# A change to a kernel

A Trainium2 kernel in raw Bass. Each change is traced through the code before it is run; then its result is given, and at the end why.

## The inputs

From the reference program:

~~~python
kernel_name = 'mk_recurrent_d1_jaxref_r8_1667d9'
~~~

The reference program's inputs, by name, type and shape:

~~~text
L0_attn_hidden_states: float32 [2, 1024, 256]
L0_attn_in_proj_w: float32 [1344, 256]
L0_attn_conv_w: float32 [768, 4]
L0_attn_conv_b: float32 [768]
L0_attn_dt_bias: float32 [64]
L0_attn_A_log: float32 [64]
L0_attn_D: float32 [64]
L0_attn_norm_w: float32 [512]
L0_attn_out_proj_w: float32 [256, 512]
L0_ffn_router_w: float32 [256, 8]
L0_ffn_gate_w: float32 [8, 256, 512]
L0_ffn_up_w: float32 [8, 256, 512]
L0_ffn_down_w: float32 [8, 512, 256]
~~~

## The kernel

This version passes the check below. Parts that the changes do not touch are left out, as marked.

~~~python
from contextlib import ExitStack
import concourse.bass as bass
import numpy as np
from concourse import mybir
FP32 = mybir.dt.float32
I32 = mybir.dt.int32
U32 = mybir.dt.uint32
ALU = mybir.AluOpType
ACT = mybir.ActivationFunctionType
AX = mybir.AxisListType
P = 128
BATCH, SEQ, DM = 2, 1024, 256
DIN, HEADS, HD, NST, KC = 512, 64, 8, 128, 4
EXPERTS, DFF = 8, 512
EPS = 1e-5
TOK = BATCH * SEQ
TILES = TOK // P
TB = SEQ // P
GT = 4
GROUPS = TILES // GT
GW = GT * P
QB = TB // GT
DK = DM // P
HB = DIN // P
XB = HB + 2
LEVELS = 7
SUF, NEXT = LEVELS - 1, LEVELS
SLOTS = NEXT + 1
XSLOTS = SUF + 1
KF = DFF // P
NT = TILES + EXPERTS - 1
WE = DK * DFF * 2 + KF * DM
RW = HEADS + EXPERTS
XW = DM + 2
OW = DM + 1
ZW = OW + DM
FXN = 4
RING_A, RING_D = 3, 5
C_ID, C_SUM, C_ONE, C_TRI, C_SHIFT = 0, 1, SLOTS + 1, SLOTS + 2, SLOTS + 3
C_MASK = C_SHIFT + 1
C_REACH = C_MASK + LEVELS - 1
N_CONST = C_REACH + 4
V_BIAS, V_ALOG, V_D = 0, HEADS, 2 * HEADS
LOG1P_DEGREE = 8
FACTORS = LOG1P_DEGREE // 2
# ... lines 46 to 59 left out
def log1p_factors():
    cheb = np.polynomial.chebyshev.Chebyshev.interpolate(
        lambda u: np.log1p(u) / u, LOG1P_DEGREE, domain=[0, 1])
    lead = cheb.convert(kind=np.polynomial.Polynomial, domain=[0, 1], window=[0, 1]).coef[-1]
    roots = [r for r in cheb.roots() if r.imag > 0]
    assert len(roots) == FACTORS and lead > 0
    return [(s ** 0.5, -s ** 0.5 * r.real, s * r.imag ** 2)
            for r, s in zip(roots, [lead] + [1.0] * (FACTORS - 1))]
BLOCKS = HB + XB
CUT = [0, 2, 5, 8]
CHUNKS = {"rank": (1, 0), "conv": (0, 1), "flush": (0, 0), "pair": (3, 0), "head": (1, 1), "norm": (0, 0),
          "mid": (0, 5), "turn": (2, 0), "tail": (1, 0)}
ORDER = [*range(HB, BLOCKS), *range(HB)]
# ... lines 73 to 91 left out
def schedule():
    first = [("conv", 0, i) for i in ORDER]
    steps = first[:3] + [("rank", 0, 0)] + first[3:] + [("flush", 0, ORDER[-1]), ("pair", 0, 0), ("head", 0, 0),
                                                        ("turn", 0, 0)]
    for b in range(BATCH):
        steps += steps_of(b * TB, b == BATCH - 1)
    out, place, a, d = [], {}, 3 * GROUPS, 0
    for kind, t, i in steps:
        place[kind, t, i] = (a, d)
        out.append((kind, t, i, a, d))
        a, d = a + CHUNKS[kind][0], d + CHUNKS[kind][1]
    return out, place, a, d
def mixer_moe_kernel(nc, x_in, w_main, w_dr, conv_c, head_v, norm_c, w_out, w_gate, w_up, w_down,
                     consts, out):
    STEPS, AT, A_END, D_END = schedule()
    FIRST = STEPS.index(("pair", 0, 0, *AT["pair", 0, 0]))
    A_P1 = 3 * GROUPS
    FACTOR = [tuple(float(v) for v in f) for f in log1p_factors()]
    x_dram = x_in.rearrange("(t p) d -> p t d", p=P)
    xs_dram = nc.dram_tensor("x_by_expert", [NT * P, XW], FP32).ap()
    z_dram = nc.dram_tensor("final_rows", [TOK + 2, DM], FP32).ap()
    o_dram = nc.dram_tensor("mixer_rows", [TOK + 2, ZW], FP32).ap()
    xs_tiles = xs_dram.rearrange("(t p) d -> p t d", p=P)
    o_tiles = o_dram[0:TOK, :].rearrange("(t p) d -> p t d", p=P)
    with ExitStack() as ctx:
        def sb(name, cols, dt=FP32):
            return ctx.enter_context(nc.sbuf_tensor(name, [P, cols], dt))
        def sem(name):
            return ctx.enter_context(nc.semaphore(name))
        CONST = sb("CONST", N_CONST * P)[:, :].rearrange("p (m t) -> p m t", m=N_CONST)
        W_MAIN = sb("W_MAIN", DK * 2 * (DIN + P))[:, :].rearrange("p (k n) -> p k n", k=DK)
        W_DR = sb("W_DR", DK * RW)[:, :].rearrange("p (k n) -> p k n", k=DK)
        CONVC = sb("CONVC", XB * 5)[:, :].rearrange("p (b j) -> p b j", j=5)
        HEADV = sb("HEADV", 3 * HEADS)
        DPART = sb("DPART", 1)
        NORMC = sb("NORMC", HB)
        W_OUT = sb("W_OUT", HB * DM)[:, :].rearrange("p (b n) -> p b n", b=HB)
        DT = sb("DT", TILES * HEADS)
        DA = sb("DA", TILES * HEADS)
        PROB = sb("PROB", TILES)
        POS = sb("POS", TILES, U32)
        EXPERT_OF = sb("EXPERT_OF", NT + 1, I32)
        MHALF = sb("MHALF", TILES)
        EA = sb("EA", HEADS)
        ZERO = sb("ZERO", XW)[:, :]
        ARENA_COLS = 41740
        ARENA = sb("ARENA", ARENA_COLS)
        EARLY = 4
        WEXP_FLAT = ARENA[:, FXN * XW:FXN * XW + EXPERTS * WE]
        WEXP = WEXP_FLAT.rearrange("p (e c) -> p e c", e=EXPERTS)
        place = [0]
        def part(cols):
            at = place[0]
            place[0] += cols
            assert place[0] <= ARENA_COLS, place[0]
            return ARENA[:, at:at + cols]
        XNT = part(DK * TOK).rearrange("p (k t) -> p k t", k=DK)
        HIST = part(XB * (KC - 1)).rearrange("p (b j) -> p b j", b=XB)
        CARRY = part(XB * (KC - 1)).rearrange("p (b j) -> p b j", b=XB)
        CTERM = part(XB * (KC - 1)).rearrange("p (b j) -> p b j", b=XB)
        XBC, GATE = [], []
        for _ in range(2):
# ... lines 154 to 158 left out
        XS = [part(XSLOTS * DIN).rearrange("p (l c) -> p l c", l=XSLOTS) for _ in range(2)]
        E = part(SLOTS * P).rearrange("p (l c h) -> p l c h", l=SLOTS, c=2)
        ETOT = [part(P).rearrange("p (c h) -> p c h", c=2) for _ in range(2)]
        E2 = [part(XSLOTS * HEADS).rearrange("p (l h) -> p l h", l=XSLOTS) for _ in range(2)]
        GM = [part((LEVELS - 1) * P).rearrange("p (l t) -> p l t", l=LEVELS - 1) for _ in range(2)]
        GD = [part(2) for _ in range(2)]
        GJUNK = part(2 * P)
        W0 = [part(P) for _ in range(2)]
        W1 = [part(P) for _ in range(2)]
        ET = [part(DIN) for _ in range(2)]
        ETN = [part(P) for _ in range(2)]
        ETS = [part(P) for _ in range(2)]
        DAR = [part(4 * HEADS).rearrange("p (c r h) -> p c r h", c=2, r=2) for _ in range(2)]
        Y = [part(DIN).rearrange("p (b t) -> p b t", b=HB) for _ in range(2)]
        PR = part(DIN // 2)
        HG = [part(DIN).rearrange("p (b t) -> p b t", b=HB) for _ in range(2)]
        SQ = [part(DIN).rearrange("p (b t) -> p b t", b=HB) for _ in range(2)]
        S = part(DIN)
        S1 = part(DIN)
        BT = [part(P) for _ in range(2)]
        XT = [part(DIN) for _ in range(2)]
        O = [part(OW) for _ in range(2)]
        ZERO1 = part(XW)
        SPP = part(GT * HEADS)
        SPQ = part(FACTORS * GT * HEADS).rearrange("p (f c) -> p f c", f=FACTORS)
        SPB = part(FACTORS)
        place[0] = conv_end
        X = part(TILES * XW).rearrange("p (t d) -> p t d", d=XW)
        XN = X
        XNS = [part(GT * DM).rearrange("p (c d) -> p c d", c=GT) for _ in range(2)]
        XTS = [part(GT * DM).rearrange("p (c k t) -> p c k t", c=GT, k=DK) for _ in range(2)]
        STATS = part(TILES * 6).rearrange("p (t s) -> p t s", t=TILES)
        MV = part(TILES * 2).rearrange("p (t s) -> p t s", t=TILES)
        VE = part(TILES)
        RS = part(TILES)
        DTR = part(TILES * RW)
        TE = TILES * EXPERTS
        SIG, R1, R2, HOT, RANK, TOTS = (part(TE) for _ in range(6))
        CUM = [part(TE), part(TE)]
        IOTA, IOTAF = part(EXPERTS), part(EXPERTS)
        IOTAT, IOTATF = part(NT * EXPERTS), part(NT * EXPERTS)
        FIRST_OF = part(TILES)
        CNTI, CNTS = part(EXPERTS).bitcast(I32), part(EXPERTS).bitcast(I32)
        CNTF, BASE128 = part(EXPERTS), part(EXPERTS)
        ENDS = [part(EXPERTS), part(EXPERTS)]
        LE = part(NT * EXPERTS)
        EXF = part(NT)
        POSF = part(TILES)
        IOTAK = part(TILES)
        place[0] = 0
        FX = [part(XW) for _ in range(FXN)]
        place[0] = FXN * XW + EXPERTS * WE
        FXT = [part(DM).rearrange("p (k t) -> p k t", k=DK) for _ in range(2)]
        FT = [part(DFF) for _ in range(2)]
        FG = [part(DFF) for _ in range(2)]
        FH = [part(DFF) for _ in range(2)]
        FHT = [part(DFF).rearrange("p (k t) -> p k t", k=KF) for _ in range(2)]
        TZ = [part(DM) for _ in range(2)]
        FY = [part(DM) for _ in range(2)]
        TOKENS = part(NT).bitcast(U32)
        ZG = [part(ZW) for _ in range(FXN)]
        RV = [part(1) for _ in range(FXN)]
        RN = [part(1) for _ in range(FXN)]
        GATED = [part(DM) for _ in range(2)]
        PROD = [part(DM) for _ in range(2)]
        BANKS = [ctx.enter_context(nc.psum_tensor(f"BANK{i}", [P, 512], FP32)) for i in range(RING_A + RING_D)]
        BA, BD = BANKS[:RING_A], BANKS[RING_A:]
        def sems(names):
            return [sem(n) for n in names.split()]
        a_written, a_moved, d_written, d_moved = sems("a_written a_moved d_written d_moved")
# ... lines 229 to 240 left out
        gd_ready, w0_ready, w1_ready, hg_ready, sq_made, p_chain, y_chain = sems(
            "gd_ready w0_ready w1_ready hg_ready sq_made p_chain y_chain")
        o_stored = sems("o_stored0 o_stored1")
        expert_loaded = [sem(f"expert_loaded{e}") for e in range(EXPERTS)]
        experts_in = sem("experts_in")
        fx_loaded = [sem(f"fx_loaded{i}") for i in range(FXN)]
        fxt_full, fxt_ready, fg_full, fu_full, ft_ready, fa_ready, fh_ready, fht_full, fht_ready, fy_full = sems(
            "fxt_full fxt_ready fg_full fu_full ft_ready fa_ready fh_ready fht_full fht_ready fy_full")
        tz_ready, fy_ready, token_kept, prod_made, z_made = sems("tz_ready fy_ready token_kept prod_made z_made")
        rows_made, rn_var, rn_ready, z_stored = sems("rows_made rn_var rn_ready z_stored")
        zg_loaded = [sem(f"zg_loaded{i}") for i in range(FXN)]
        z_scattered = sems("z_scattered0 z_scattered1")
        block = ctx.enter_context(nc.Block())
        SP_OPS = FACTORS + 1
        def ident():
            return CONST[:, C_ID, :]
        def odd(ap, lev):
            m = 1 << lev
            if len(ap.shape) == 2:
                return ap.rearrange("p (q o m) -> p q o m", o=2, m=m)[:, :, 1, :]
            return ap.rearrange("p b (q o m) -> p b q o m", o=2, m=m)[:, :, :, 1, :]
        BX, BG, BU, BH = ([BANKS[i], BANKS[4 + i]] for i in range(4))
        Z_CHUNKS = (LEVELS - 1) // 2
        OFF, NEW = Z_CHUNKS, Z_CHUNKS + 1
        def bank_of_a(n):
            return BA[n % RING_A]
        def bank_of_d(n):
            return BD[n % RING_D]
        def a_of(kind, t, j=0):
            return AT[kind, t, 0][0] + j + 1
        def d_of(kind, t, j=0):
            return AT[kind, t, 0][1] + j + 1
        def conv_of(q, i):
            return AT["conv", q, i][1] + 1
        def before(q, i):
            n = ORDER.index(i)
            return None if n == 0 or (q > 0 and n in CUT) else ORDER[n - 1]
        def nth_acc(q, i):
            return q * XB + i - HB + 1
        def nth_tanh(q, i):
            return q * BLOCKS + ORDER.index(i) + 1
        def cols_of(t):
            return slice((t % GT) * P, (t % GT + 1) * P)
        def heads_of(ap, t, n=1):
            return ap[:, t * HEADS:(t + n) * HEADS]
        def load_expert(e):
            signal = expert_loaded[e]
            nc.sync.dma_start(WEXP[:, e, 0:DK * DFF].rearrange("p (k n) -> p k n", k=DK),
                            w_gate[e].rearrange("(k p) n -> p k n", p=P)).then_inc(signal, 16)
            nc.sync.dma_start(WEXP[:, e, DK * DFF:2 * DK * DFF].rearrange("p (k n) -> p k n", k=DK),
                            w_up[e].rearrange("(k p) n -> p k n", p=P)).then_inc(signal, 16)
            nc.sync.dma_start(WEXP[:, e, 2 * DK * DFF:].rearrange("p (k n) -> p k n", k=KF),
                            w_down[e].rearrange("(k p) n -> p k n", p=P)).then_inc(signal, 16)
        @block.sync
        def _(sp):
            consts_dram = consts.rearrange("p (m t) -> p m t", m=N_CONST)
            for g in range(GROUPS):
                if g == 1:
                    sp.dma_start(CONST[:, 0:C_SUM, :], consts_dram[:, 0:C_SUM, :]).then_inc(ident_in, 16)
                    sp.dma_start(W_DR, w_dr.rearrange("(k p) n -> p k n", p=P)).then_inc(ident_in, 16)
                sp.dma_start(X[:, g * GT:(g + 1) * GT, 0:DM],
                             x_dram[:, g * GT:(g + 1) * GT, :]).then_inc(x_loaded[g], 16)
            sp.dma_start(CONST[:, C_SUM:, :], consts_dram[:, C_SUM:, :]).then_inc(consts_in, 16)
            sp.dma_start(HEADV[:, :], head_v[0:1, :].to_broadcast([P, 3 * HEADS])).then_inc(consts_in, 16)
            for r in range(2):
                sp.dma_start(DPART[r * HEADS:(r + 1) * HEADS, :],
                             head_v[:, V_D:V_D + HEADS].rearrange("o h -> h o")).then_inc(consts_in, 16)
            sp.dma_start(CONVC, conv_c.rearrange("p (b j) -> p b j", j=KC + 1)).then_inc(consts_in, 16)
            sp.dma_start(NORMC[:, :], norm_c).then_inc(consts_in, 16)
            sp.dma_start(W_OUT, w_out.rearrange("(b p) n -> p b n", p=P)).then_inc(consts_in, 16)
            sp.dma_start(W_MAIN, w_main.rearrange("(k p) n -> p k n", p=P)).then_inc(w_loaded, 16)
            sp.wait_ge(zero_made, 1)
            for par, unused in enumerate((ZERO, ZERO1)):
                n = (NT + 1 - par) // 2
                sp.dma_start(xs_tiles[:, par::2, :], unused.unsqueeze(1).to_broadcast([P, n, XW])).then_inc(slots_zeroed, 16)
            sp.dma_start(o_dram[0:TOK, OW:ZW], x_in).then_inc(rows_made, 16)
            sp.dma_start(o_dram[TOK:TOK + 2, 0:OW], ZERO[0:2, 0:OW]).then_inc(rows_made, 16)
            sp.dma_start(o_dram[TOK:TOK + 2, OW:ZW], ZERO[0:2, 0:DM]).then_inc(rows_made, 16)
            for t in range(TILES):
                sp.wait_ge(a_moved, a_of("tail", t))
                sp.dma_start(o_tiles[:, t:t + 1, 0:OW], O[t % 2].unsqueeze(1)).then_inc(o_stored[t % 2], 16)
                if t == TB + GT:
                    sp.wait_ge(hg_ready, TB + GT)
                    sp.wait_ge(scattered, 16 * TILES)
                    for k in range(FXN):
                        sp.dma_start(FX[k].unsqueeze(1), xs_tiles[:, k:k + 1, :]).then_inc(fx_loaded[k], 16)
                    for e in range(EARLY):
                        load_expert(e)
            def count_expert(e):
                sp.wait_ge(expert_loaded[e], 3 * 16)
                sp.sem_inc(experts_in, 1)
            for e in range(EARLY):
                count_expert(e)
            for par in range(2):
                sp.wait_ge(o_stored[par], 16 * (TILES // 2))
            for e in range(EARLY, EXPERTS):
                load_expert(e)
            for e in range(EARLY, EXPERTS):
                count_expert(e)
            def load_x(k, slot):
                sp.wait_ge(fh_ready, k - (FXN - 1))
                sp.dma_start(FX[slot].unsqueeze(1), xs_tiles[:, bass.ds(k, 1), :]).then_inc(fx_loaded[slot], 16)
            with sp.Fori(1, NT // FXN) as i:
                for slot in range(FXN):
                    load_x(i * FXN + slot, slot)
            for k in range(NT // FXN * FXN, NT):
                load_x(k, k % FXN)
            for par in range(2):
                sp.wait_ge(z_scattered[par], 16 * ((NT + 1 - par) // 2))
            rows = TOK // GROUPS
            for g in range(GROUPS):
                sp.dma_start(out[g * rows:(g + 1) * rows, :], z_dram[g * rows:(g + 1) * rows, :]).then_inc(z_stored, 16)
            sp.wait_ge(z_stored, 16 * GROUPS)
        @block.gpsimd
        def _(pool):
# ... lines 356 to 359 left out
            nc.gpsimd.memset(ZERO1[:, DM:DM + 1], float(TOK + 1))
            nc.gpsimd.memset(ZERO1[:, DM + 1:XW], 0.0).then_inc(zero_made, 1)
            nc.gpsimd.memset(MHALF[:, :], -0.5)
            for f in range(FACTORS):
# ... lines 364 to 378 left out
            for t in range(TILES):
                pool.indirect_dma_start(
                    out=xs_dram, out_offset=bass.IndirectOffsetOnAxis(ap=POS[:, t:t + 1], axis=0),
                    in_=XN[:, t, :], in_offset=None).then_inc(scattered, 16)
            pool.wait_ge(scattered, 16 * TILES)
            pool.wait_ge(da_ready, 1)
            def sources(t):
# ... lines 386 to 389 left out
                nc.gpsimd.tensor_tensor(
                    out=E2[par], in0=E[:, 0:XSLOTS, par, :],
                    in1=heads_of(DT, t).unsqueeze(1).to_broadcast([P, XSLOTS, HEADS]), op=ALU.mult).then_inc(e2_ready, 1)
                pool.wait_ge(e2_ready, t + 1)
                pool.wait_ge(a_moved, a_of("head", t))
                for slot in range(XSLOTS):
# ... lines 396 to 398 left out
                    nc.gpsimd.tensor_tensor(
                        out=XS[par][:, slot, :].rearrange("p (a h) -> p a h", a=HD),
                        in0=E2[par][:, slot, :].unsqueeze(1).to_broadcast([P, HD, HEADS]),
                        in1=XT[par].rearrange("p (a h) -> p a h", a=HD), op=ALU.mult).then_inc(x_scaled, 1)
            def pool_step(kind, t, i, a, d):
                par = t % 2
                if kind == "head" and t == 0:
                    sources(0)
                if kind == "mid":
                    q, u = t // GT, t % TB
                    pool.wait_ge(a_moved, a_of("turn", t, 1))
                    if t > 1:
                        pool.wait_ge(hg_ready, t - 1)
                    nc.gpsimd.tensor_tensor(
                        out=Y[par], in0=XBC[q % 2][:, 0:HB, cols_of(t)],
                        in1=ETS[par].unsqueeze(1).to_broadcast([P, HB, P]), op=ALU.mult).then_inc(y0_ready, 1)
                    if t > 0:
                        pool.wait_ge(d_moved, d_of("mid", t - 1, NEW))
# ... lines 417 to 432 left out
            def gather_rows(k):
                pool.wait_ge(token_kept, k + 1)
                if k >= FXN:
                    pool.wait_ge(z_made, k - FXN + 1)
                pool.indirect_dma_start(
                    out=ZG[k % FXN], out_offset=None, in_=o_dram,
                    in_offset=bass.IndirectOffsetOnAxis(ap=TOKENS[:, k:k + 1], axis=0)).then_inc(zg_loaded[k % FXN], 16)
            def inverse_norm(k):
                pool.wait_ge(rn_var, k + 1)
                nc.gpsimd.tensor_tensor(out=RN[k % FXN], in0=RV[k % FXN], in1=MHALF[:, 0:1],
                                        op=ALU.pow).then_inc(rn_ready, 1)
            def scatter_z(k):
                pool.wait_ge(z_made, k + 1)
                pool.indirect_dma_start(
                    out=z_dram, out_offset=bass.IndirectOffsetOnAxis(ap=TOKENS[:, k:k + 1], axis=0),
                    in_=FY[k % 2], in_offset=None).then_inc(z_scattered[k % 2], 16)
# ... lines 449 to 456 left out
        def _(act):
# ... lines 458 to 481 left out
            def conv_tanh(q, i):
                blk, bank = i - HB, bank_of_d(AT["conv", q, i][1])
                act.wait_ge(taps_done, nth_acc(q, i))
                nc.scalar.activation(bank[:, :], XBC[q % 2][:, blk, :], ACT.Tanh).then_inc(tanh_done, 1)
            def softplus_squares(g):
                if g > 0:
                    act.wait_ge(sp_chain, (g - 1) * SP_OPS + FACTORS)
                for f in range(FACTORS):
                    ins = nc.scalar.activation(SPQ[:, f, :], heads_of(DA, g * GT, GT), ACT.Square,
                                               scale=FACTOR[f][0], bias=SPB[:, f:f + 1])
                ins.then_inc(spq_made, 1)
            def act_step(kind, t, i, a, d):
# ... lines 494 to 528 left out
                if kind == "head":
                    if t > 1:
                        act.wait_ge(x_scaled, (t - 1) * XSLOTS)
                    act.wait_ge(a_written, a + 1)
                    nc.scalar.activation(XT[par], bank_of_a(a)[:, :], ACT.Copy).then_inc(a_moved, 1)
                    act.wait_ge(gd_ready, 2 * t + 2)
                    if t > 1:
                        act.wait_ge(a_moved, a_of("turn", t - 2, 1))
                    nc.scalar.activation(W0[par].rearrange("p (r h) -> p r h", r=2),
                                         heads_of(DT, t).unsqueeze(1).to_broadcast([P, 2, HEADS]), ACT.Copy,
                                         scale=GD[par][:, 0:1]).then_inc(w0_ready, 1)
                if kind == "turn":
                    if t > 1:
# ... lines 542 to 557 left out
                if kind == "tail":
                    act.wait_ge(a_written, a + 1)
                    if t > 1:
                        act.wait_ge(o_stored[par], 16 * (t // 2))
                    nc.scalar.activation(O[par], bank_of_a(a)[:, 0:OW], ACT.Copy).then_inc(a_moved, 1)
            act.wait_ge(taps_halved, 1)
            for s in STEPS[:3]:
# ... lines 565 to 567 left out
            act.wait_ge(abs_ready, 1)
            nc.scalar.activation(DA[:, :], DA[:, :], ACT.Exp, scale=-1.0).then_inc(u_ready, 1)
            act.wait_ge(u_ready, 1)
            act.wait_ge(spb_made, 1)
# ... lines 572 to 575 left out
            for s in STEPS[3:]:
                act_step(*s)
            def gate(k, par):
                act.wait_ge(fg_full, k + 1)
                nc.scalar.activation(FT[par], BG[par][:, :], ACT.Tanh, scale=0.5)
                nc.scalar.activation(FG[par], BG[par][:, :], ACT.Copy).then_inc(ft_ready, 1)
            def turned(k, par):
                act.wait_ge(fxt_full, k + 1)
                nc.scalar.activation(FXT[par], BX[par][:, 0:DM].rearrange("p (k t) -> p k t", k=DK),
                                     ACT.Copy).then_inc(fxt_ready, 1)
            def hidden(k, par):
                act.wait_ge(fht_full, k + 1)
                nc.scalar.activation(FHT[par], BH[par][:, :].rearrange("p (k t) -> p k t", k=KF),
                                     ACT.Copy).then_inc(fht_ready, 1)
            def output(k, par):
                act.wait_ge(fy_full, k + 1)
                nc.scalar.activation(TZ[par], BX[par][:, DM:2 * DM], ACT.Tanh, scale=0.5).then_inc(tz_ready, 1)
            turned(0, 0)
            gate(0, 0)
            turned(1, 1)
            gate(1, 1)
            turned(2, 0)
            hidden(0, 0)
            with act.Fori(0, (NT - 3) // 2) as i:
                for par in range(2):
                    k = i * 2 + (2 + par)
                    gate(k, par)
                    turned(k + 1, 1 - par)
                    hidden(k - 1, 1 - par)
                    output(k - 2, par)
            gate(NT - 1, 0)
            hidden(NT - 2, 1)
            output(NT - 3, 0)
            hidden(NT - 1, 0)
            output(NT - 2, 1)
            output(NT - 1, 0)
        @block.tensor
        def _(pe):
            pe.wait_ge(ident_in, 16 * 2)
# ... lines 615 to 631 left out
            def bank_a(n):
                pe.wait_ge(a_moved, n - RING_A + 1)
                return bank_of_a(n)
            def bank_d(n):
                if n >= RING_D:
                    pe.wait_ge(d_moved, n - RING_D + 1)
                return bank_of_d(n)
            def pe_step(kind, t, i, a, d):
# ... lines 640 to 673 left out
                if kind == "turn":
# ... lines 675 to 682 left out
                    pe.wait_ge(w0_ready, t + 1)
                    nc.tensor.transpose(bank[:, 2 * P:3 * P], W0[par], ident()).then_inc(a_written, 1)
                if kind == "mid":
                    for lev in range(1, LEVELS):
# ... lines 687 to 706 left out
                    pe.wait_ge(x_scaled, (t + 1) * XSLOTS)
                    pe.wait_ge(a_moved, a_of("turn", t, 1))
                    nc.tensor.matmul(bank[:, :], lhsT=BT[par], rhs=XS[par][:, SUF, :], start=True,
                                     stop=True).then_inc(d_written, 1)
# ... lines 711 to 728 left out
                pe_step(*s)
            pe.wait_ge(a_moved, A_END)
            pe.wait_ge(d_moved, D_END)
            def turn(k, par, slot, loads):
                pe.wait_ge(fx_loaded[slot], loads)
                pe.wait_ge(fy_ready, k + 1)
                for j in range(DK):
                    ins = nc.tensor.transpose(BX[par][:, j * P:(j + 1) * P], FX[slot][:, j * P:(j + 1) * P], ident())
                ins.then_inc(fxt_full, 1)
            def gate_up(k, par):
                e = pe.value_load(EXPERT_OF[0:1, bass.ds(k, 1)], min_val=0, max_val=EXPERTS - 1)
                pe.wait_ge(experts_in, e + 1)
                pe.wait_ge(fxt_ready, k + 1)
                for at, bank, full in ((0, BG[par], fg_full), (DK * DFF, BU[par], fu_full)):
                    for j in range(DK):
                        ins = nc.tensor.matmul(bank[:, :], lhsT=FXT[par][:, j, :],
                                               rhs=WEXP_FLAT[:, bass.ds(e * WE + (at + j * DFF), DFF)],
                                               start=(j == 0), stop=(j == DK - 1))
                    ins.then_inc(full, 1)
            def hidden(k, par):
                pe.wait_ge(fh_ready, k + 1)
                for j in range(KF):
                    ins = nc.tensor.transpose(BH[par][:, j * P:(j + 1) * P], FH[par][:, j * P:(j + 1) * P], ident())
                ins.then_inc(fht_full, 1)
            def down(k, par):
                e = pe.value_load(EXPERT_OF[0:1, bass.ds(k, 1)], min_val=0, max_val=EXPERTS - 1)
                pe.wait_ge(fht_ready, k + 1)
                for j in range(KF):
                    ins = nc.tensor.matmul(BX[par][:, DM:2 * DM], lhsT=FHT[par][:, j, :],
                                           rhs=WEXP_FLAT[:, bass.ds(e * WE + (2 * DK * DFF + j * DM), DM)],
                                           start=(j == 0), stop=(j == KF - 1))
                ins.then_inc(fy_full, 1)
            turn(0, 0, 0, 16)
            gate_up(0, 0)
            turn(1, 1, 1, 16)
            gate_up(1, 1)
            turn(2, 0, 2, 16)
            hidden(0, 0)
            with pe.Fori(0, (NT - 3) // FXN) as i:
                for j in range(FXN):
                    k, par, slot = i * FXN + (2 + j), j % 2, (3 + j) % FXN
                    gate_up(k, par)
                    turn(k + 1, 1 - par, slot, i * 16 + (16 if slot == 3 else 32))
                    hidden(k - 1, 1 - par)
                    down(k - 2, par)
            gate_up(NT - 1, 0)
            hidden(NT - 2, 1)
            down(NT - 3, 0)
            hidden(NT - 1, 0)
            pe.wait_ge(fy_ready, NT - 3 + 5)
            down(NT - 2, 1)
            down(NT - 1, 0)
        @block.vector
        def _(dve):
            chain = [0]
            def link(ins):
                chain[0] += 1
                ins.then_inc(dve_chain, 1)
                dve.wait_ge(dve_chain, chain[0])
            def tt(out, a, b, op):
                return nc.vector.tensor_tensor(out=out, in0=a, in1=b, op=op)
            def variances(g):
# ... lines 791 to 800 left out
                nc.vector.tensor_scalar_add(VE[:, g * GT:(g + 1) * GT].unsqueeze(2), MV[:, g * GT:(g + 1) * GT, 1:2],
                                            EPS).then_inc(var_ready, 1)
            variances(0)
            for g in range(GROUPS):
# ... lines 805 to 814 left out
            def by_expert(ap):
                return ap.rearrange("p (t e) -> p t e", e=EXPERTS)
            def over_tiles(ap):
                return ap.unsqueeze(1).to_broadcast([P, TILES, EXPERTS])
            def over_experts(ap):
                return ap.unsqueeze(2).to_broadcast([P, TILES, EXPERTS])
            dve.wait_ge(consts_in, 16 * 7)
            nc.vector.tensor_scalar(CONVC, CONVC, 0.5, None, ALU.mult).then_inc(taps_halved, 1)
            dve.wait_ge(iota_made, 1)
            nc.vector.tensor_copy(XN[:, :, DM:DM + 1], IOTAK.bitcast(I32).unsqueeze(2))
# ... lines 825 to 827 left out
            link(nc.vector.tensor_scalar_add(SIG, SIG, 1.0))
            link(nc.vector.reciprocal(SIG, SIG))
            link(nc.vector.reduce_max(PROB[:, :], by_expert(SIG), AX.X))
            nc.vector.tensor_scalar(XN[:, :, DM + 1:XW], PROB[:, :].unsqueeze(2), 0.5, None, ALU.mult)
            link(tt(by_expert(R1), by_expert(SIG), over_experts(PROB[:, :]), ALU.is_equal))
            link(tt(by_expert(R2), by_expert(R1), over_tiles(IOTAF), ALU.mult))
            link(nc.vector.tensor_reduce(FIRST_OF, by_expert(R2), AX.X, ALU.min))
            tt(by_expert(HOT), over_tiles(IOTAF), over_experts(FIRST_OF), ALU.is_equal).then_inc(hot_ready, 1)
            dve.wait_ge(a_moved, A_P1)
            by_head = DTR.rearrange("p (t c) -> p t c", c=RW)[:, :, 0:HEADS]
            tt(DT[:, :].rearrange("p (t h) -> p t h", h=HEADS), by_head,
               HEADV[:, V_BIAS:V_BIAS + HEADS].unsqueeze(1).to_broadcast([P, TILES, HEADS]), ALU.add).then_inc(v_ready, 1)
            rank = AT["rank", 0, 0][0]
            dve.wait_ge(a_written, rank + 1)
# ... lines 842 to 874 left out
            def softplus(g, k):
                dt, u = heads_of(DT, g * GT, GT), heads_of(DA, g * GT, GT)
                if k == 0:
                    dve.wait_ge(spq_made, g + 1)
                else:
                    dve.wait_ge(sp_chain, g * SP_OPS + k)
                if k < FACTORS:
                    ins = nc.vector.scalar_tensor_tensor(out=SPP, in0=SPQ[:, k, :], scalar=FACTOR[k][2],
                                                         in1=u if k == 0 else SPP, op0=ALU.add, op1=ALU.mult)
                else:
                    ins = nc.vector.scalar_tensor_tensor(out=dt, in0=dt, scalar=0.0, in1=SPP, op0=ALU.max, op1=ALU.add)
                ins.then_inc(sp_chain, 1)
            def rates(n):
                twice = [P, 2, 2, HEADS]
                dve.wait_ge(sp_chain, (n // 2 + 1) * SP_OPS)
                tt(DAR[n % 2], heads_of(DT, 2 * n, 2).rearrange("p (c h) -> p c h", c=2).unsqueeze(2).to_broadcast(twice),
                   EA[:, :].unsqueeze(1).unsqueeze(1).to_broadcast(twice), ALU.mult).then_inc(da_ready, 1)
            def first_softplus(n):
                if n == 0:
                    dve.wait_ge(ea_ready, 2)
                if n < SP_OPS:
                    softplus(0, n)
                elif n < SP_OPS + 2:
                    rates(n - SP_OPS)
            def carry(q):
                for j in range(KC - 1):
                    n = KC - 1 - j
                    w = CONVC[:, :, j:j + 1].to_broadcast([P, XB, n])
                    to = CARRY if j == 0 else CTERM[:, :, 0:n]
                    if j > 1:
                        dve.wait_ge(carry_chain, q // QB * 5 + 2 * j - 1)
                    tt(to, HIST[:, :, j:], w, ALU.mult).then_inc(carry_chain, 1)
                    if j > 0:
                        dve.wait_ge(carry_chain, q // QB * 5 + 2 * j)
                        tt(CARRY[:, :, 0:n], CARRY[:, :, 0:n], to, ALU.add).then_inc(carry_chain, 1)
# ... lines 910 to 927 left out
            def conv_silu(q, i):
                bank = bank_of_d(AT["conv", q, i][1])
                dve.wait_ge(tanh_done, nth_tanh(q, i))
                if i < HB:
                    half, other, to = GATE[q % 2][:, i, :], bank[:, :], GATE[q % 2][:, i, :]
                else:
                    half, other, to = bank[:, :], XBC[q % 2][:, i - HB, :], XBC[q % 2][:, i - HB, :]
                nc.vector.scalar_tensor_tensor(out=to, in0=half, scalar=1.0, in1=other,
                                               op0=ALU.add, op1=ALU.mult).then_inc(d_moved, 1)
            def dve_step(kind, t, i, a, d):
# ... lines 938 to 949 left out
                if kind == "head":
# ... lines 951 to 962 left out
                    nc.vector.scalar_tensor_tensor(
                        out=W1[par].rearrange("p (r h) -> p r h", r=2),
                        in0=E[:, NEXT, par, :].unsqueeze(1).to_broadcast([P, 2, HEADS]), scalar=GD[par][:, 1:2],
                        in1=heads_of(DT, t).unsqueeze(1).to_broadcast([P, 2, HEADS]),
                        op0=ALU.mult, op1=ALU.mult).then_inc(w1_ready, 1)
                if kind == "mid":
                    dve.wait_ge(a_moved, a_of("turn", t, 1))
                    def z_of(lev):
                        at = ((lev - 1) % 2) * HB * 64
                        return bank_of_d(d + (lev - 1) // 2)[:, at:at + HB * 64].rearrange("p (b n) -> p b n", b=HB)
                    def scale(lev):
                        if lev == 0:
                            pairs = XBC[q % 2][:, 0:HB, cols_of(t)].rearrange("p b (q o) -> p b q o", o=2)[:, :, :, 0]
                            decay = ETN[par].rearrange("p (q o) -> p q o", o=2)[:, :, 0]
                            tt(PR.rearrange("p (b q) -> p b q", b=HB), pairs,
                               decay.unsqueeze(1).to_broadcast([P, HB, 64]), ALU.mult).then_inc(p_chain, 1)
                            return
                        if lev % 2 == 1:
                            dve.wait_ge(d_written, d + lev // 2 + 1)
                        z = z_of(lev)
                        tt(z, z, ET[par][:, (lev - 1) * 64:lev * 64].unsqueeze(1).to_broadcast([P, HB, 64]),
                           ALU.mult).then_inc(p_chain, 1)
                    def add(lev):
                        dve.wait_ge(p_chain, t * P_TILE + lev + 1)
                        if lev == 0:
# ... lines 988 to 1002 left out
                    P_TILE, Y_TILE = LEVELS + 1, (LEVELS + 1) // 2
# ... lines 1004 to 1015 left out
                    tt(z, z, ET[par][:, (LEVELS - 1) * 64:].unsqueeze(1).to_broadcast([P, HB, P]),
                       ALU.mult).then_inc(p_chain, 1)
                    add(LEVELS - 1)
                    dve.wait_ge(p_chain, (t + 1) * P_TILE)
                    tt(Y[par], Y[par], z, ALU.add).then_inc(d_moved, 1)
                    dve.wait_ge(d_written, d + NEW + 1)
                    dve.wait_ge(s1_ready, t + 1)
                    tt(S, bank_of_d(d + NEW)[:, :], S1, ALU.add).then_inc(d_moved, 1)
                    dve.wait_ge(d_moved, d + NEW)
                    dve.wait_ge(d_moved, conv_of(q, HB - 1))
                    if t > 1:
                        dve.wait_ge(a_moved, a_of("tail", t - 2))
                        dve.wait_ge(sq_made, t - 1)
                    tt(HG[par], Y[par], GATE[q % 2][:, :, cols_of(t)], ALU.mult).then_inc(hg_ready, 1)
            for n, s in enumerate(STEPS):
                dve_step(*s)
# ... lines 1032 to 1034 left out
            def expert_half(k, par, slot):
                dve.wait_ge(ft_ready, k + 1)
                nc.vector.scalar_tensor_tensor(out=FG[par], in0=FT[par], scalar=1.0, in1=FG[par],
                                               op0=ALU.add, op1=ALU.mult).then_inc(fa_ready, 1)
                nc.vector.tensor_copy(TOKENS[:, k:k + 1], FX[slot][:, DM:DM + 1]).then_inc(token_kept, 1)
                dve.wait_ge(fu_full, k + 1)
                dve.wait_ge(fa_ready, k + 1)
                nc.vector.scalar_tensor_tensor(out=FH[par], in0=BU[par][:, :], scalar=FX[slot][:, DM + 1:XW], in1=FG[par],
                                               op0=ALU.mult, op1=ALU.mult).then_inc(fh_ready, 1)
            def row_variance(k):
                dve.wait_ge(zg_loaded[k % FXN], 16 * (k // FXN + 1))
                nc.vector.tensor_scalar(RV[k % FXN], ZG[k % FXN][:, DM:OW], 16 * 0.25 / DIN, 16 * EPS,
                                        ALU.mult, ALU.add).then_inc(rn_var, 1)
            def expert_output(k, par):
                slot = k % FXN
                dve.wait_ge(tz_ready, k + 1)
                nc.vector.scalar_tensor_tensor(out=GATED[par], in0=TZ[par], scalar=1.0, in1=BX[par][:, DM:2 * DM],
                                               op0=ALU.add, op1=ALU.mult).then_inc(fy_ready, 1)
                dve.wait_ge(rn_ready, k + 1)
                dve.wait_ge(fy_ready, k + 5)
                nc.vector.scalar_tensor_tensor(out=PROD[par], in0=ZG[slot][:, 0:DM], scalar=RN[slot], in1=GATED[par],
                                               op0=ALU.mult, op1=ALU.mult).then_inc(prod_made, 1)
                if k > 1:
                    dve.wait_ge(z_scattered[par], 16 * (k // 2))
                dve.wait_ge(prod_made, k + 1)
                tt(FY[par], PROD[par], ZG[slot][:, OW:ZW], ALU.add).then_inc(z_made, 1)
            for k in range(NT + 2):
                if k < NT:
                    expert_half(k, k % 2, k % FXN)
# ... lines 1064 to 1067 left out
def kernel(**inputs):
    import concourse.bacc as bacc
    from concourse.bass_utils import run_bass_kernel_spmd
    def get(name):
        return np.ascontiguousarray(inputs[name])
    def by_p(a):
        return a.reshape(HEADS, HD, *a.shape[1:]).swapaxes(0, 1).reshape(a.shape)
    w_in = get("L0_attn_in_proj_w")
    gate, x, bc, dt = w_in[:DIN], w_in[DIN:2 * DIN], w_in[2 * DIN:2 * DIN + 2 * NST], w_in[2 * DIN + 2 * NST:]
# ... lines 1077 to 1093 left out
    args = [nc.dram_tensor(f"in_{n}", a.shape, FP32, kind="ExternalInput").ap() for n, a in arrays.items()]
    out = nc.dram_tensor("out_0_dram", [TOK, DM], FP32, kind="ExternalOutput").ap()
# ... lines 1096 to 1099 left out
~~~

## The check

Each version is built for the chip and then run in the instruction-level simulator with its race detector on. The run must end, and the outputs must be finite and agree with the reference within bounds. A version can fail by a data race, a semaphore race, a deadlock, NaN or inf, wrong values, a read of memory that it has not written, or a refusal by the build. The simulator fills memory that was never written with NaN and refuses most reads of bytes that still belong to an earlier tile. The race detector takes semaphore waits and drains, with what follows from them, as order. Queue order serves between TensorE's matmuls and transposes, except in the row-tile case below; on another engine it does not order a compute instruction's write after an earlier compute instruction's read, whatever the distance. It also counts as data races, when nothing orders them, two engines on one PSUM bank and 32-partition quadrant, reads included; two matmuls from different row tiles of one tiling mode into one bank and quadrant; and two Pool instructions in which different Q7 cores both read or both write the same 16 partitions, the cores being counted from each operand's start partition. A wait on an engine's compute instruction covers its earlier compute instructions. Most reads of SBUF or PSUM bytes last written under another tensor's name are refused, padding included.

## Change 1, to the kernel above

~~~diff
--- before.py
+++ after.py
@@ -35,6 +35,7 @@
 OW = DM + 1
 ZW = OW + DM
 FXN = 4
+WSLOTS = 8
 RING_A, RING_D = 3, 5
 C_ID, C_SUM, C_ONE, C_TRI, C_SHIFT = 0, 1, SLOTS + 1, SLOTS + 2, SLOTS + 3
 C_MASK = C_SHIFT + 1
@@ -137,8 +138,7 @@
         ARENA_COLS = 41740
         ARENA = sb("ARENA", ARENA_COLS)
         EARLY = 4
-        WEXP_FLAT = ARENA[:, FXN * XW:FXN * XW + EXPERTS * WE]
-        WEXP = WEXP_FLAT.rearrange("p (e c) -> p e c", e=EXPERTS)
+        WEXP = ARENA[:, FXN * XW:FXN * XW + WSLOTS * WE].rearrange("p (e c) -> p e c", e=WSLOTS)
         place = [0]
         def part(cols):
             at = place[0]
@@ -207,18 +207,18 @@
         IOTAK = part(TILES)
         place[0] = 0
         FX = [part(XW) for _ in range(FXN)]
-        place[0] = FXN * XW + EXPERTS * WE
+        place[0] = FXN * XW + WSLOTS * WE
         FXT = [part(DM).rearrange("p (k t) -> p k t", k=DK) for _ in range(2)]
         FT = [part(DFF) for _ in range(2)]
         FG = [part(DFF) for _ in range(2)]
-        FH = [part(DFF) for _ in range(2)]
-        FHT = [part(DFF).rearrange("p (k t) -> p k t", k=KF) for _ in range(2)]
+        FH = [part(DFF) for _ in range(3)]
         TZ = [part(DM) for _ in range(2)]
         FY = [part(DM) for _ in range(2)]
         TOKENS = part(NT).bitcast(U32)
         ZG = [part(ZW) for _ in range(FXN)]
         RV = [part(1) for _ in range(FXN)]
         RN = [part(1) for _ in range(FXN)]
+        PB = part(NT)
         GATED = [part(DM) for _ in range(2)]
         PROD = [part(DM) for _ in range(2)]
         BANKS = [ctx.enter_context(nc.psum_tensor(f"BANK{i}", [P, 512], FP32)) for i in range(RING_A + RING_D)]
@@ -241,11 +241,10 @@
         gd_ready, w0_ready, w1_ready, hg_ready, sq_made, p_chain, y_chain = sems(
             "gd_ready w0_ready w1_ready hg_ready sq_made p_chain y_chain")
         o_stored = sems("o_stored0 o_stored1")
-        expert_loaded = [sem(f"expert_loaded{e}") for e in range(EXPERTS)]
-        experts_in = sem("experts_in")
+        w_in = [sem(f"w_in{i}") for i in range(WSLOTS)]
         fx_loaded = [sem(f"fx_loaded{i}") for i in range(FXN)]
-        fxt_full, fxt_ready, fg_full, fu_full, ft_ready, fa_ready, fh_ready, fht_full, fht_ready, fy_full = sems(
-            "fxt_full fxt_ready fg_full fu_full ft_ready fa_ready fh_ready fht_full fht_ready fy_full")
+        fxt_full, fxt_ready, fg_full, fu_full, ft_ready, fa_ready, fh_ready, fy_full = sems(
+            "fxt_full fxt_ready fg_full fu_full ft_ready fa_ready fh_ready fy_full")
         tz_ready, fy_ready, token_kept, prod_made, z_made = sems("tz_ready fy_ready token_kept prod_made z_made")
         rows_made, rn_var, rn_ready, z_stored = sems("rows_made rn_var rn_ready z_stored")
         zg_loaded = [sem(f"zg_loaded{i}") for i in range(FXN)]
@@ -283,14 +282,14 @@
             return slice((t % GT) * P, (t % GT + 1) * P)
         def heads_of(ap, t, n=1):
             return ap[:, t * HEADS:(t + n) * HEADS]
-        def load_expert(e):
-            signal = expert_loaded[e]
-            nc.sync.dma_start(WEXP[:, e, 0:DK * DFF].rearrange("p (k n) -> p k n", k=DK),
-                            w_gate[e].rearrange("(k p) n -> p k n", p=P)).then_inc(signal, 16)
-            nc.sync.dma_start(WEXP[:, e, DK * DFF:2 * DK * DFF].rearrange("p (k n) -> p k n", k=DK),
-                            w_up[e].rearrange("(k p) n -> p k n", p=P)).then_inc(signal, 16)
-            nc.sync.dma_start(WEXP[:, e, 2 * DK * DFF:].rearrange("p (k n) -> p k n", k=KF),
-                            w_down[e].rearrange("(k p) n -> p k n", p=P)).then_inc(signal, 16)
+        def load_expert(k):
+            slot, signal = k % WSLOTS, w_in[k % WSLOTS]
+            e = nc.sync.value_load(EXPERT_OF[0:1, k:k + 1], min_val=0, max_val=EXPERTS - 1)
+            for at, w in ((0, w_gate), (DK * DFF, w_up)):
+                nc.sync.dma_start(WEXP[:, slot, at:at + DK * DFF].rearrange("p (k n) -> p k n", k=DK).unsqueeze(1),
+                                  w[bass.ds(e, 1)].rearrange("e (k p) n -> p e k n", p=P)).then_inc(signal, 16)
+            nc.sync.dma_start(WEXP[:, slot, 2 * DK * DFF:].rearrange("p (k n) -> p k n", k=KF).unsqueeze(1),
+                              w_down[bass.ds(e, 1)].rearrange("e (k p) n -> p e k n", p=P)).then_inc(signal, 16)
         @block.sync
         def _(sp):
             consts_dram = consts.rearrange("p (m t) -> p m t", m=N_CONST)
@@ -326,25 +325,17 @@
                         sp.dma_start(FX[k].unsqueeze(1), xs_tiles[:, k:k + 1, :]).then_inc(fx_loaded[k], 16)
                     for e in range(EARLY):
                         load_expert(e)
-            def count_expert(e):
-                sp.wait_ge(expert_loaded[e], 3 * 16)
-                sp.sem_inc(experts_in, 1)
-            for e in range(EARLY):
-                count_expert(e)
             for par in range(2):
                 sp.wait_ge(o_stored[par], 16 * (TILES // 2))
-            for e in range(EARLY, EXPERTS):
-                load_expert(e)
-            for e in range(EARLY, EXPERTS):
-                count_expert(e)
-            def load_x(k, slot):
+            for k in range(EARLY, WSLOTS):
+                load_expert(k)
+            for k in range(FXN, NT):
                 sp.wait_ge(fh_ready, k - (FXN - 1))
-                sp.dma_start(FX[slot].unsqueeze(1), xs_tiles[:, bass.ds(k, 1), :]).then_inc(fx_loaded[slot], 16)
-            with sp.Fori(1, NT // FXN) as i:
-                for slot in range(FXN):
-                    load_x(i * FXN + slot, slot)
-            for k in range(NT // FXN * FXN, NT):
-                load_x(k, k % FXN)
+                sp.dma_start(FX[k % FXN].unsqueeze(1), xs_tiles[:, k:k + 1, :]).then_inc(fx_loaded[k % FXN], 16)
+                later = k + WSLOTS - FXN
+                if later < NT:
+                    sp.wait_ge(fy_full, later - WSLOTS + 1)
+                    load_expert(later)
             for par in range(2):
                 sp.wait_ge(z_scattered[par], 16 * ((NT + 1 - par) // 2))
             rows = TOK // GROUPS
@@ -583,32 +574,17 @@
                 act.wait_ge(fxt_full, k + 1)
                 nc.scalar.activation(FXT[par], BX[par][:, 0:DM].rearrange("p (k t) -> p k t", k=DK),
                                      ACT.Copy).then_inc(fxt_ready, 1)
-            def hidden(k, par):
-                act.wait_ge(fht_full, k + 1)
-                nc.scalar.activation(FHT[par], BH[par][:, :].rearrange("p (k t) -> p k t", k=KF),
-                                     ACT.Copy).then_inc(fht_ready, 1)
             def output(k, par):
                 act.wait_ge(fy_full, k + 1)
-                nc.scalar.activation(TZ[par], BX[par][:, DM:2 * DM], ACT.Tanh, scale=0.5).then_inc(tz_ready, 1)
+                nc.scalar.activation(TZ[par], BX[par][:, DM:2 * DM], ACT.Tanh, scale=PB[:, k:k + 1]).then_inc(tz_ready, 1)
             turned(0, 0)
-            gate(0, 0)
-            turned(1, 1)
-            gate(1, 1)
-            turned(2, 0)
-            hidden(0, 0)
-            with act.Fori(0, (NT - 3) // 2) as i:
-                for par in range(2):
-                    k = i * 2 + (2 + par)
-                    gate(k, par)
-                    turned(k + 1, 1 - par)
-                    hidden(k - 1, 1 - par)
-                    output(k - 2, par)
-            gate(NT - 1, 0)
-            hidden(NT - 2, 1)
-            output(NT - 3, 0)
-            hidden(NT - 1, 0)
-            output(NT - 2, 1)
-            output(NT - 1, 0)
+            for k in range(NT + 2):
+                if k < NT:
+                    gate(k, k % 2)
+                if k + 1 < NT:
+                    turned(k + 1, (k + 1) % 2)
+                if k > 1:
+                    output(k - 2, k % 2)
         @block.tensor
         def _(pe):
             pe.wait_ge(ident_in, 16 * 2)
@@ -729,55 +705,40 @@
                 pe_step(*s)
             pe.wait_ge(a_moved, A_END)
             pe.wait_ge(d_moved, D_END)
-            def turn(k, par, slot, loads):
-                pe.wait_ge(fx_loaded[slot], loads)
+            def turn(k, par, slot):
+                pe.wait_ge(fx_loaded[slot], 16 * (k // FXN + 1))
                 pe.wait_ge(fy_ready, k + 1)
                 for j in range(DK):
                     ins = nc.tensor.transpose(BX[par][:, j * P:(j + 1) * P], FX[slot][:, j * P:(j + 1) * P], ident())
                 ins.then_inc(fxt_full, 1)
             def gate_up(k, par):
-                e = pe.value_load(EXPERT_OF[0:1, bass.ds(k, 1)], min_val=0, max_val=EXPERTS - 1)
-                pe.wait_ge(experts_in, e + 1)
+                pe.wait_ge(w_in[k % WSLOTS], 48 * (k // WSLOTS + 1))
                 pe.wait_ge(fxt_ready, k + 1)
+                if k > 1:
+                    pe.wait_ge(fh_ready, k - 1)
                 for at, bank, full in ((0, BG[par], fg_full), (DK * DFF, BU[par], fu_full)):
-                    for j in range(DK):
-                        ins = nc.tensor.matmul(bank[:, :], lhsT=FXT[par][:, j, :],
-                                               rhs=WEXP_FLAT[:, bass.ds(e * WE + (at + j * DFF), DFF)],
-                                               start=(j == 0), stop=(j == DK - 1))
+                    for f in range(KF):
+                        for j in range(DK):
+                            ins = nc.tensor.matmul(bank[:, f * P:(f + 1) * P],
+                                                   lhsT=WEXP[:, k % WSLOTS, at + j * DFF + f * P:at + j * DFF + (f + 1) * P],
+                                                   rhs=FXT[par][:, j, :], start=(j == 0), stop=(j == DK - 1))
                     ins.then_inc(full, 1)
-            def hidden(k, par):
+            def down(k, par):
                 pe.wait_ge(fh_ready, k + 1)
                 for j in range(KF):
-                    ins = nc.tensor.transpose(BH[par][:, j * P:(j + 1) * P], FH[par][:, j * P:(j + 1) * P], ident())
-                ins.then_inc(fht_full, 1)
-            def down(k, par):
-                e = pe.value_load(EXPERT_OF[0:1, bass.ds(k, 1)], min_val=0, max_val=EXPERTS - 1)
-                pe.wait_ge(fht_ready, k + 1)
-                for j in range(KF):
-                    ins = nc.tensor.matmul(BX[par][:, DM:2 * DM], lhsT=FHT[par][:, j, :],
-                                           rhs=WEXP_FLAT[:, bass.ds(e * WE + (2 * DK * DFF + j * DM), DM)],
-                                           start=(j == 0), stop=(j == KF - 1))
+                    at = 2 * DK * DFF + j * DM
+                    ins = nc.tensor.matmul(BX[par][:, DM:2 * DM], lhsT=FH[k % 3][:, j * P:(j + 1) * P],
+                                           rhs=WEXP[:, k % WSLOTS, at:at + DM], start=(j == 0), stop=(j == KF - 1))
                 ins.then_inc(fy_full, 1)
-            turn(0, 0, 0, 16)
-            gate_up(0, 0)
-            turn(1, 1, 1, 16)
-            gate_up(1, 1)
-            turn(2, 0, 2, 16)
-            hidden(0, 0)
-            with pe.Fori(0, (NT - 3) // FXN) as i:
-                for j in range(FXN):
-                    k, par, slot = i * FXN + (2 + j), j % 2, (3 + j) % FXN
-                    gate_up(k, par)
-                    turn(k + 1, 1 - par, slot, i * 16 + (16 if slot == 3 else 32))
-                    hidden(k - 1, 1 - par)
-                    down(k - 2, par)
-            gate_up(NT - 1, 0)
-            hidden(NT - 2, 1)
-            down(NT - 3, 0)
-            hidden(NT - 1, 0)
-            pe.wait_ge(fy_ready, NT - 3 + 5)
-            down(NT - 2, 1)
-            down(NT - 1, 0)
+            turn(0, 0, 0)
+            for k in range(NT + 2):
+                if k < NT:
+                    gate_up(k, k % 2)
+                if k + 1 < NT:
+                    turn(k + 1, (k + 1) % 2, (k + 1) % FXN)
+                if k > 1:
+                    pe.wait_ge(fy_ready, k + 1)
+                    down(k - 2, k % 2)
         @block.vector
         def _(dve):
             chain = [0]
@@ -828,7 +789,7 @@
             link(nc.vector.tensor_scalar_add(SIG, SIG, 1.0))
             link(nc.vector.reciprocal(SIG, SIG))
             link(nc.vector.reduce_max(PROB[:, :], by_expert(SIG), AX.X))
-            nc.vector.tensor_scalar(XN[:, :, DM + 1:XW], PROB[:, :].unsqueeze(2), 0.5, None, ALU.mult)
+            nc.vector.tensor_scalar(XN[:, :, DM + 1:XW], PROB[:, :].unsqueeze(2), 0.25, None, ALU.mult)
             link(tt(by_expert(R1), by_expert(SIG), over_experts(PROB[:, :]), ALU.is_equal))
             link(tt(by_expert(R2), by_expert(R1), over_tiles(IOTAF), ALU.mult))
             link(nc.vector.tensor_reduce(FIRST_OF, by_expert(R2), AX.X, ALU.min))
@@ -1036,14 +997,16 @@
                 dve.wait_ge(ft_ready, k + 1)
                 nc.vector.scalar_tensor_tensor(out=FG[par], in0=FT[par], scalar=1.0, in1=FG[par],
                                                op0=ALU.add, op1=ALU.mult).then_inc(fa_ready, 1)
+                nc.vector.tensor_copy(PB[:, k:k + 1], FX[slot][:, DM + 1:XW])
                 nc.vector.tensor_copy(TOKENS[:, k:k + 1], FX[slot][:, DM:DM + 1]).then_inc(token_kept, 1)
                 dve.wait_ge(fu_full, k + 1)
                 dve.wait_ge(fa_ready, k + 1)
-                nc.vector.scalar_tensor_tensor(out=FH[par], in0=BU[par][:, :], scalar=FX[slot][:, DM + 1:XW], in1=FG[par],
-                                               op0=ALU.mult, op1=ALU.mult).then_inc(fh_ready, 1)
+                if k > 2:
+                    dve.wait_ge(fy_full, k - 2)
+                tt(FH[k % 3], BU[par][:, :], FG[par], ALU.mult).then_inc(fh_ready, 1)
             def row_variance(k):
                 dve.wait_ge(zg_loaded[k % FXN], 16 * (k // FXN + 1))
-                nc.vector.tensor_scalar(RV[k % FXN], ZG[k % FXN][:, DM:OW], 16 * 0.25 / DIN, 16 * EPS,
+                nc.vector.tensor_scalar(RV[k % FXN], ZG[k % FXN][:, DM:OW], 4 * 0.25 / DIN, 4 * EPS,
                                         ALU.mult, ALU.add).then_inc(rn_var, 1)
             def expert_output(k, par):
                 slot = k % FXN
@@ -1057,7 +1020,8 @@
                 if k > 1:
                     dve.wait_ge(z_scattered[par], 16 * (k // 2))
                 dve.wait_ge(prod_made, k + 1)
-                tt(FY[par], PROD[par], ZG[slot][:, OW:ZW], ALU.add).then_inc(z_made, 1)
+                nc.vector.scalar_tensor_tensor(out=FY[par], in0=PROD[par], scalar=PB[:, k:k + 1], in1=ZG[slot][:, OW:ZW],
+                                               op0=ALU.mult, op1=ALU.add).then_inc(z_made, 1)
             for k in range(NT + 2):
                 if k < NT:
                     expert_half(k, k % 2, k % FXN)
~~~

### Trace

1. Hunks in order.
- `WSLOTS = 8`; `WEXP` becomes a slotted view of ARENA, `WEXP_FLAT` goes.
- Late arena: `FH` gets three buffers, `FHT` goes, `PB` (NT columns) is added.
- Semaphores: `w_in[8]` replaces `expert_loaded` and `experts_in`; `fht_full` and `fht_ready` go.
- `load_expert(k)` loads the weights of row tile k, with its expert read by `nc.sync.value_load`.
- SP: the counts go, loads 4..7 follow the o_stored waits, and an unrolled loop refills FX and weights.
- ACT: `hidden` goes, the tanh scale is `PB`, the loop is unrolled.
- PE: gate and up come out transposed, `down` reads FH directly, BH is unused.
- DVE: 0.5 becomes 0.25, PB is copied, FH loses its factor, 16 becomes 4, FY multiplies by PB.

2. Constants. NT = 16+8-1 = 23, WE = 2·512·2+4·256 = 3072, XW = 258. The weights take columns 1032 to 25608, as before. Afterwards FH+FHT fall from 2048 to 1536 columns and PB adds 23, so the late part shrinks. A slot occupies exactly the columns an expert did.

3. Does the transposed product have the right layout? Gate: lhsT is `[128 dm, 128 f]`, rhs is FXT `[128 dm, 128 tokens]`, the output is `[f, tokens]` at `bank[:, f*P:(f+1)*P]`. FH keeps that, so `lhsT=FH[k % 3][:, j*P:(j+1)*P]` is `[f, tokens]` for chunk j. The rhs is w_down rows jP.. by 256 columns, and the output is `[tokens, DM]`. Correct without a transpose.

4. Do four groups in one bank disturb each other? `start=(j == 0)` for f=1 clears the bits of the whole bank, but f=0 has already received both j=0 and j=1. The Trainium skill (PSUM) says only bits are cleared, not data, and only groups still open suffer. The groups are nested f outside, j inside, so none is open. Closed.

5. Do the scales agree? FG = 2·silu(g). Old FH was prob·silu·up, so old BX was y. New FH is 2·silu·up, so BX is B = 2y/prob. The tanh argument is 0.25·prob·B = y/2, as before. GATED is old·2/prob; FY multiplies by 0.25·prob, giving half; RN is (4v)^-0.5 instead of (16v)^-0.5, giving twice. The product is 1. Unused rows have column DM+1 zero, giving PB = 0 and finite results.

6. Who writes EXPERT_OF before SP's first `value_load`, at t == 12? The writer is in omitted lines. SP has passed `sp.wait_ge(hg_ready, TB + GT)`, a DVE count in the twelfth tile, and `scattered` at 256. The routing temporaries (`EXF`, `LE`) lie from `conv_end` on, over memory the mixer tiles reuse, so the conversion out of them must precede those tiles. A DVE writer is covered by hg_ready. The printed lines show no later writer. The bounds 0..7 match the old PE loads for every k.

7. Shapes of the DMAs: SBUF `[P,1,2,512]` against `w[ds(e,1)]` rearranged to `p e k n` = `[128,1,2,512]`; down is `[P,1,4,256]` on both sides. Partition is dim 0 and the last dim is contiguous. Both sides match, and a plain copy from SP is allowed.

8. SP loop. k=4: wait fh_ready ≥ 1, load FX[0], later = 8, wait fy_full ≥ 1, load slot 0. k=12: fh_ready ≥ 9, FX[0]; later = 16, fy_full ≥ 9, slot 0. k=18: later = 22, fy_full ≥ 15, slot 6. k=22: later = 26, none. Slot reuse: expert tile later-8 is last read by down(later-8), which is fy_full ≥ later-7. FX reuse: tile k-4 is read by turn(k-4) and by the DVE copies ahead of FH, all covered by fh_ready ≥ k-3. Closed.

9. `w_in` counts: three DMAs of 16 make 48, and gate_up waits `48 * (k // WSLOTS + 1)`. Can the load for k+8 fill k's count? It starts only after down(k), which PE issues after that wait. Every load 0..22 is awaited. Closed.

10. PSUM bank BG/BU[par]. gate_up(k) waits `fh_ready, k - 1`, so expert_half(k-2), behind ft_ready, has finished both reads. That also frees FT and FG for ACT's gate(k). turned(k+1) overwrites FXT read by gate_up(k-1), which fxt_full covers as an earlier PE instruction.

11. Bank BX. expert_output(k) waits `fy_ready, k + 5` right after its own increment, so the count starts at 4; the initial increment lies in omitted lines. turn(m) waits m+1, meaning expert_output(m-4) has read that bank. down(k-2) waits fy_ready ≥ k+1, expert_output(k-4), same parity. k=2: 3, met at once. k=23: 24, output(19), before down(21). k=24: 25, output(20), before down(22). The ACT read by turned(k) is closed for k<23 by gate_up's `fxt_ready`; at k=23 and 24 the last turns were already awaited by gate_up(21) and gate_up(22). This replaces the old tail wait.

12. FH with three buffers: `if k > 2: dve.wait_ge(fy_full, k - 2)` means down(k-3) is done. k=3 waits 1, k=22 waits 20. TZ[par] is rewritten by output(k-2) after fy_full, which follows the fy_ready wait for expert_output(k-4). Closed.

13. PB: the copy precedes fh_ready; down(k) waits fh_ready and output(k) waits fy_full, so ACT reads it written. DVE reads it in FY after `prod_made, k + 1`, which covers earlier DVE work. `scale=` takes a [P,1] operand, legal for ACT. PB's bytes were mixer bytes under the same tensor ARENA; DVE arrives through ft_ready behind PE's A_END and D_END waits.

14. Could the four engines wait in a ring? PE at k needs half(k-2), output(k-3), then half(k-2) for down. DVE half(k) needs gate_up(k) and down(k-3), from PE iteration k-1. The calls after it are partly omitted; with output(k-2) following half(k), it needs down(k-2), in PE iteration k. turn(4) at k=3 needs FX 4, which needs fh_ready 1, and output(0), which needs down(0) at k=2. turn(5) needs FX 5, behind fy_full ≥ 1, also k=2. Weights for tile 8 need only down(0). No cycle.

15. Slots 4..7 are still loaded after the same o_stored waits; slots 0..3 at the same point. The removed `hidden` stages took only BH, FHT and their two semaphores, and no printed wait on those remains.

16. No fault was found. The riskiest new access is SP's `value_load` of EXPERT_OF at t == 12, closed by hg_ready as far as the print shows; next is the BX reuse, closed by `pe.wait_ge(fy_ready, k + 1)`. The remaining doubt lies in the omitted EXPERT_OF writer and the builder's handling of 23 SP register loads. The forecast is a pass.

Verdict before the run: it passes the check (chance of passing: 83 in 100).

### Result

The version passed the check. It also gave the right result on a Trainium2 chip.

## Why change 1 passed

A near version failed with a data race:

~~~text
PsumBankConflict: PSUM bank conflict (core 0): PE WRITE(BANK2) and the earlier DVE READ(BANK2) both use PSUM bank 2, partitions 0-31, and nothing orders them: the earlier instruction is DVE instruction #647 and engine PE is only synchronized with DVE instructions through #643.
Prior Instruction I-5481 : DVE TensorTensor wait:S[fa_ready]>=1 out=[dt.float32@ARENA_set+28168:[[41740, 128], [1, 512]]] in=[dt.float32@BANK2_set:[[512, 128], [1, 512]], dt.float32@ARENA_set+27144:[[41740, 128], [1, 512]]] op=AluOpType.mult  update:S[fh_ready]++1
[cut]
~~~

From that version to this one:

~~~diff
--- before.py
+++ after.py
@@ -212,5 +212,5 @@
         FT = [part(DFF) for _ in range(2)]
         FG = [part(DFF) for _ in range(2)]
-        FH = [part(DFF) for _ in range(2)]
+        FH = [part(DFF) for _ in range(3)]
         TZ = [part(DM) for _ in range(2)]
         FY = [part(DM) for _ in range(2)]
@@ -715,4 +715,6 @@
                 pe.wait_ge(w_in[k % WSLOTS], 48 * (k // WSLOTS + 1))
                 pe.wait_ge(fxt_ready, k + 1)
+                if k > 1:
+                    pe.wait_ge(fh_ready, k - 1)
                 for at, bank, full in ((0, BG[par], fg_full), (DK * DFF, BU[par], fu_full)):
                     for f in range(KF):
@@ -726,5 +728,5 @@
                 for j in range(KF):
                     at = 2 * DK * DFF + j * DM
-                    ins = nc.tensor.matmul(BX[par][:, DM:2 * DM], lhsT=FH[par][:, j * P:(j + 1) * P],
+                    ins = nc.tensor.matmul(BX[par][:, DM:2 * DM], lhsT=FH[k % 3][:, j * P:(j + 1) * P],
                                            rhs=WEXP[:, k % WSLOTS, at:at + DM], start=(j == 0), stop=(j == KF - 1))
                 ins.then_inc(fy_full, 1)
@@ -1000,5 +1002,7 @@
                 dve.wait_ge(fu_full, k + 1)
                 dve.wait_ge(fa_ready, k + 1)
-                tt(FH[par], BU[par][:, :], FG[par], ALU.mult).then_inc(fh_ready, 1)
+                if k > 2:
+                    dve.wait_ge(fy_full, k - 2)
+                tt(FH[k % 3], BU[par][:, :], FG[par], ALU.mult).then_inc(fh_ready, 1)
             def row_variance(k):
                 dve.wait_ge(zg_loaded[k % FXN], 16 * (k // FXN + 1))
~~~

The easiest place to break is the reuse of bank BU. BG is read by ACT alone, in `gate(k-2)`, which the `fxt_ready` wait already covers. In the old loop PE ran `hidden(0, 0)`, with `pe.wait_ge(fh_ready, k + 1)`, before `gate_up(2)`. That stage is gone, and the same wait now stands in `down`, which PE issues after `gate_up(k)` in each trip. So `gate_up(2)` needs its own order behind `expert_half(0)`. It has it: `if k > 1: pe.wait_ge(fh_ready, k - 1)` gives 1 at k=2 and 21 at k=22.

The near version lacks this wait. It also keeps two FH buffers with no `fy_full` wait, so `expert_half(2)` is not ordered behind the reads of `down(0)`; the printed message does not report that. Its message names a DVE multiply reading BANK2, waiting `S[fa_ready]>=1` and updating `fh_ready`. BANK2 is `BU[0]`, and ARENA columns 27144 and 28168 are `FG[0]` and `FH[0]`, so the reader is the multiply of `expert_half(0)`. The PE writer is likely the first up matmul of `gate_up(2)`. The `fxt_ready` and `w_in` waits there do not cover that multiply: PE was synchronized with DVE only through #643, and the read is #647.

The deciding rule is in the check: two engines on one PSUM bank and quadrant need an order. The Trainium skill (PSUM) says such an overlap raises an error on the chip, and here the matmul could also overwrite values not yet read. The near version on a chip is not run.

The trace in hindsight. The forecast was right. Step 10 decided it: `gate_up(k)` waits `fh_ready, k - 1`, so `expert_half(k-2)` has finished with the bank. One step is false. Step 15 says the removed stages "took only BH, FHT and their two semaphores"; PE's `hidden` also held `pe.wait_ge(fh_ready, k + 1)`, which ordered BU reuse and which step 10's wait replaces. Step 16 ranked the `value_load` and BX above this place, which the near run shows to be the fragile one. Steps 6, 11 and 14 rested partly on left-out lines: the EXPERT_OF writer, the initial `fy_ready` increment and the DVE tail. The pass settles these for the check, along with the builder's handling of 23 SP register loads; the separate chip run gave the right result.

To carry over. When a pipeline stage is removed and its wait moves to a later call, check which earlier bank writes that wait used to order, and find the wait that now stands before the first rewrite of each bank.
